# A change to a kernel

A Trainium2 kernel in raw Bass. Each change is traced through the code before it is run; then its result is given, and at the end why.

## The inputs

From the reference program:

~~~python
kernel_name = 'mk_cond_seq_d4_seqx_r4_98c09a'
~~~

The reference program's inputs, by name, type and shape:

~~~text
x: float32 [2, 1024, 256]
cond_1024: float32 [2, 256]
L0_cond_attention_weights: float32 [256, 16]
L0_cond_temperature: float32 [1, 1, 16]
L0_cond_values: float32 [256, 16, 64]
L0_cond_operator: float32 [1024, 256]
L0_cond_ff1: float32 [512, 256]
L0_cond_ff1_bias: float32 [1, 1, 256]
L0_cond_ff2: float32 [256, 256]
L0_cond_ff2_bias: float32 [1, 1, 256]
L0_cond_ln_gamma: float32 [256]
L0_cond_ln_beta: float32 [256]
L1_cond_norm1_w: float32 [256]
L1_cond_film1_w: float32 [256, 512]
L1_cond_film1_b: float32 [512]
L1_cond_q_w: float32 [256, 256]
L1_cond_q_b: float32 [256]
L1_cond_k_w: float32 [256, 256]
L1_cond_k_b: float32 [256]
L1_cond_v_w: float32 [256, 256]
L1_cond_v_b: float32 [256]
L1_cond_proj_w: float32 [256, 256]
L1_cond_proj_b: float32 [256]
L1_cond_norm2_w: float32 [256]
L1_cond_film2_w: float32 [256, 512]
L1_cond_film2_b: float32 [512]
L1_cond_mlp_w1: float32 [256, 1024]
L1_cond_mlp_b1: float32 [1024]
L1_cond_mlp_w2: float32 [1024, 256]
L1_cond_mlp_b2: float32 [256]
L2_cond_ln_g: float32 [256]
L2_cond_ln_b: float32 [256]
L2_cond_Wg: float32 [256, 256]
L2_cond_bg: float32 [256]
L2_cond_Wb: float32 [256, 256]
L2_cond_bb: float32 [256]
L2_cond_Wqkv: float32 [768, 256]
L2_cond_bqkv: float32 [768]
L2_cond_Wp: float32 [256, 256]
L2_cond_bp: float32 [256]
L2_cond_W1: float32 [1024, 256]
L2_cond_b1: float32 [1024]
L2_cond_W2: float32 [256, 1024]
L2_cond_b2: float32 [256]
L3_cond_W_ada: float32 [256, 256]
L3_cond_b_ada: float32 [256]
L3_cond_ln1_g: float32 [256]
L3_cond_ln1_b: float32 [256]
L3_cond_Wqkv: float32 [3072, 256]
L3_cond_qn_g: float32 [64]
L3_cond_qn_b: float32 [64]
L3_cond_kn_g: float32 [64]
L3_cond_kn_b: float32 [64]
L3_cond_Wout: float32 [256, 1024]
L3_cond_mlp_g: float32 [256]
L3_cond_mlp_b: float32 [256]
L3_cond_Wgate: float32 [8, 256]
L3_cond_fc1s: float32 [8, 1024, 256]
L3_cond_b1s: float32 [8, 1024]
L3_cond_fc2s: float32 [8, 256, 1024]
L3_cond_b2s: float32 [8, 256]
~~~

## The kernel

This version passes the check below. Parts that the changes do not touch are left out, as marked.

~~~python
from contextlib import ExitStack
import concourse.bass as bass
from concourse import mybir
F32 = mybir.dt.float32
BF16 = mybir.dt.bfloat16
F32R = mybir.dt.float32r
U32 = mybir.dt.uint32
ALU = mybir.AluOpType
ACT = mybir.ActivationFunctionType
AX = mybir.AxisListType
P = 128
B, S, D = 2, 1024, 256
# ... lines 13 to 17 left out
TC = C // P
# ... lines 19 to 85 left out
class Film:
# ... lines 87 to 111 left out
    def dve_gains(self, dve):
# ... lines 113 to 119 left out
        for i in range(2):
            for k in range(KF):
                dve.tensor_scalar(g["gain"][:, i, k, :], raw[:, i, k, :], 1.0, nw[i][:, k:k + 1],
                                  ALU.add, ALU.mult).then_inc(self.made, 1)
                dve.tensor_copy(g["shift"][:, i, k, :], raw[:, i, KF + k, :]).then_inc(self.made, 1)
# ... lines 125 to 266 left out
def layer0(nc, sems, g, w, w1, w2, w3):
    EPS_ATT, EPS_LN = 1e-30, 1e-6
    FT = H * 64 // P
    with Stage(nc, sems, "l0") as s:
# ... lines 271 to 304 left out
        (wload, awl, atts, attmax, attexp, attr, sel_m, selr, cum, rbs, cvs, rbc, ats, ops, opc, f1s, f1c, f2s,
         f2d, ch, lnd, pl, dens, los, stats, rstds, rload, whi, vlo, olo, chi, clo, ahi, alo, ohi, gained, shifted) = [s.sem(n) for n in (
             "weights", "aw", "att_scores", "att_max", "att_exp", "att_rows", "sel_made", "sel_rounded", "cumsum",
             "rb_sum", "cv_sum", "rb_copied", "at_made", "op_sum", "op_copied", "ff1_sum", "ff1_copied",
             "ff2_sum", "ff2_added", "dve_step", "normed", "pool_step", "weights_times_count", "weights_lo", "stats",
# ... lines 310 to 331 left out
        def _(pool):
# ... lines 333 to 355 left out
            def finish(c):
                for t in range(c * TC, (c + 1) * TC):
                    pool.wait_ge(lnd, t + 1)
                    pool.tensor_tensor(X[:, t, :], X[:, t, :], gam[:, :], ALU.mult).then_inc(gained, 1)
                    pool.wait_ge(gained, t + 1)
                    pool.tensor_tensor(X[:, t, :], X[:, t, :], bet[:, :], ALU.add).then_inc(shifted, 1)
# ... lines 362 to 364 left out
            for c in range(NC):
# ... lines 366 to 388 left out
                if c >= 1:
                    finish(c - 1)
            finish(NC - 1)
        @block.scalar
        def _(act):
# ... lines 394 to 423 left out
            for c in range(NC):
# ... lines 425 to 446 left out
                act.wait_ge(stats, c + 1)
# ... lines 448 to 535 left out
        def _(dve):
# ... lines 537 to 583 left out
            for c in range(NC):
# ... lines 585 to 623 left out
                dve.reciprocal(rstd[:, ts], rstd[:, ts]).then_inc(stats, 1)
# ... lines 625 to 628 left out
class NormTurn:
    def __init__(self, s, X, gain, shift, ident, banks, eps, mean=True, bufs=2, name="norm"):
        self.X, self.gain, self.shift, self.ident, self.banks = X, gain, shift, ident, banks
# ... lines 632 to 659 left out
    def act_root(self, act, c):
        act.wait_ge(self.inverse, c + 1)
        ts = slice(c * TC, (c + 1) * TC)
        act.activation(self.rstd[:, ts], self.rstd[:, ts], ACT.Sqrt).then_inc(self.root, 1)
    def dve_norm(self, dve, c):
        dve.wait_ge(self.root, c + 1)
        if c >= 2:
            dve.wait_ge(self.turned, (c - 1) * KF)
        for t in range(TC):
            tt = c * TC + t
            slot = self.xn[:, (c % 2) * TC + t, :]
            if self.mean:
                ins = dve.tensor_scalar(slot, self.X[:, tt, :], self.mv[:, tt, 0:1], self.rstd[:, tt:tt + 1],
                                        ALU.subtract, ALU.mult)
            else:
                ins = dve.tensor_scalar(slot, self.X[:, tt, :], self.rstd[:, tt:tt + 1], None, ALU.mult)
        ins.then_inc(self.normed, 1)
# ... lines 677 to 685 left out
    def act_scale(self, act, c):
        b = c * C // S
        for kf in range(KF):
            act.wait_ge(self.turned, c * KF + kf + 1)
            act.activation(self.out[:, c % self.bufs, kf, :], self.banks[kf][:, :], ACT.Identity,
                           bias=self.shift[:, kf, b:b + 1], scale=self.gain[:, kf, b:b + 1]).then_inc(self.ready, 1)
    def dve_start(self, dve):
        for c in range(2):
            self.dve_stats(dve, c)
            self.dve_norm(dve, c)
    def dve_next(self, dve, c):
        if c + 2 < NC:
            self.dve_norm(dve, c + 2)
        if c + 3 < NC:
            self.dve_stats(dve, c + 3)
    def act_start(self, act):
        self.act_root(act, 0)
        self.act_root(act, 1)
        self.act_scale(act, 0)
    def act_next(self, act, c):
        if c + 1 < NC:
            self.act_scale(act, c + 1)
        if c + 2 < NC:
            self.act_root(act, c + 2)
# ... lines 710 to 716 left out
def layer1_qkv(nc, sems, g, w, w2):
    with Stage(nc, sems, "l1qkv") as s:
# ... lines 719 to 724 left out
        nt = NormTurn(s, g["X"], g["gain"][:, 0], g["shift"][:, 0], g["ident"], bank[0:2], 1e-6, mean=False)
        kept, loaded, scaled, qks, qkc, vs, vc, qkh, qkl, vh, vl = (s.sem(n) for n in (
# ... lines 727 to 745 left out
        def _(act):
            nt.act_start(act)
            act.wait_ge(loaded, 96)
            act.activation(bqs[:, :], bq[:, :], ACT.Copy, scale=SC).then_inc(scaled, 1)
            act.wait_ge(scaled, 1)
# ... lines 751 to 764 left out
        def _(pe):
            nt.pe_turn(pe, 0)
            pe.wait_ge(loaded, 96)
            for c in range(NC):
# ... lines 769 to 779 left out
                for t in range(TC):
                    if c >= 1 and t % 2 == 0:
                        pe.wait_ge(vc, (c - 1) * TC + t + 2)
# ... lines 783 to 789 left out
        def _(dve):
# ... lines 791 to 793 left out
            def values(c):
# ... lines 795 to 797 left out
                for t in range(TC):
# ... lines 799 to 801 left out
                    dve.tensor_tensor(vf[:, t, :], bank[6 + t // 2][:, (t % 2) * D:(t % 2 + 1) * D],
                                      bv[:, :], ALU.add).then_inc(vc, 1)
                for t in range(TC):
                    dve.wait_ge(vc, c * TC + t + 1)
# ... lines 806 to 821 left out
def layer1_attention(nc, sems, g, w):
    with Stage(nc, sems, "l1att") as s:
# ... lines 824 to 848 left out
        def _(pe):
            use = [0]
            def turn(t):
                pe.wait_ge(exps, t + 1)
                for half in range(2):
                    if use[0] >= 2:
                        pe.wait_ge(emptied, use[0] - 1)
                    for i in range(TC):
                        mm = pe.transpose(ring[use[0] % 2][:, i * P:(i + 1) * P],
                                          prob[:, t % 2, (half * TC + i) * P:(half * TC + i + 1) * P], ident[:, :])
                    mm.then_inc(filled, 1)
                    use[0] += 1
# ... lines 861 to 884 left out
            for t in range(T + 1):
# ... lines 886 to 896 left out
                if t >= 1:
                    turn(t - 1)
# ... lines 899 to 902 left out
        def _(dve):
# ... lines 904 to 910 left out
            def residual(gr):
                if gr == 0:
                    dve.wait_ge(xbs, T)
                for half in range(2):
                    dve.wait_ge(filled, use[0] + 1)
                    for i in range(2):
                        t = gr * TC + half * 2 + i
                        ins = dve.scalar_tensor_tensor(X[:, t, :], ring[use[0] % 2][:, i * D:(i + 1) * D],
                                                       inv[:, t:t + 1], X[:, t, :], ALU.mult, ALU.add)
                    ins.then_inc(emptied, 1)
                    use[0] += 1
            for t in range(T + 1):
# ... lines 923 to 925 left out
                if t >= 1:
                    empty(t - 1)
                    if t % TC == 0:
# ... lines 929 to 932 left out
                        residual(gr)
# ... lines 934 to 959 left out
def layer1_mlp(nc, sems, g, w):
    F = 4 * D // P
    with Stage(nc, sems, "l1mlp") as s:
# ... lines 963 to 972 left out
        nt = NormTurn(s, X, g["gain"][:, 1], g["shift"][:, 1], g["ident"], bank[0:2], 1e-6, mean=False)
# ... lines 974 to 1003 left out
        def _(act):
# ... lines 1005 to 1009 left out
            nt.act_root(act, 0)
            high(range(2))
            nt.act_root(act, 1)
            nt.act_scale(act, 0)
            high(range(2, 4))
            for c in range(2, NC):
                nt.act_root(act, c)
# ... lines 1017 to 1065 left out
        def _(dve):
# ... lines 1067 to 1077 left out
            def residual(c):
                for t in range(c * TC, (c + 1) * TC):
                    dve.wait_ge(xbs, t + 1)
                    dve.wait_ge(downs, t // 2 + 1)
                    dve.tensor_tensor(X[:, t, :], bank[6 + t % TC // 2][:, (t % 2) * D:(t % 2 + 1) * D], xb[:, t, :],
                                      ALU.add).then_inc(downc, 1)
# ... lines 1084 to 1086 left out
            for c in range(NC):
                for j in range(F):
# ... lines 1089 to 1095 left out
                    if j == 4 and c + 2 < NC:
                        nt.dve_norm(dve, c + 2)
                if c >= 1:
                    residual(c - 1)
            residual(NC - 1)
class Heads:
# ... lines 1102 to 1104 left out
    def __init__(self, s, parts, V, out, ident, hd, vscale):
# ... lines 1106 to 1119 left out
        (self.scores, self.maxes, self.exps, self.invs, self.scaled, self.turned, self.emptied_d, self.emptied_a,
         self.outs, self.ocopied) = (s.sem(n) for n in (
             "scores", "maxes", "exps", "inverses", "scaled", "turned", "emptied_by_dve", "emptied_by_act",
# ... lines 1123 to 1163 left out
    def pe_program(self, pe):
# ... lines 1165 to 1176 left out
        def turn(g):
            pe.wait_ge(self.scaled, g + 1)
            self.need(pe, self.emptied_d, g)
            self.need(pe, self.emptied_a, g)
            for kk in range(TB):
                for half in range(2):
                    r = slice(half * P // 2, (half + 1) * P // 2)
                    mm = pe.transpose(self.ring[half][:, kk * P // 2:(kk + 1) * P // 2],
                                      self.prob[r, g % 4, kk * P:(kk + 1) * P], self.ident[r, r])
                    if kk == TB - 1:
                        mm.then_inc(self.turned, 1)
# ... lines 1188 to 1198 left out
        for g in range(TB * self.N + self.LAG + TB):
# ... lines 1200 to 1202 left out
            if 0 <= gt < TB * self.N:
                turn(gt)
# ... lines 1205 to 1219 left out
    def dve_program(self, dve):
        for g in range(TB * self.N + self.LAG):
# ... lines 1222 to 1227 left out
            if 1 <= g <= TB * self.N:
                q = (g - 1) % 4
                dve.wait_ge(self.exps, g)
                self.need(dve, self.scaled, g - 4)
# ... lines 1232 to 1252 left out
    def pool_program(self, pool):
        for g in range(TB * self.N):
            q = g % 4
            pool.wait_ge(self.invs, g + 1)
            pool.tensor_scalar(self.prob[:, q, :], self.prob[:, q, :], self.inv[:, q:q + 1], self.vscale,
                               ALU.mult, ALU.mult).then_inc(self.scaled, 1)
            if g >= self.ROUND and g % TB == 0 and (g - self.ROUND) // TB < self.side.PIECES:
                self.side.pool_split(pool, (g - self.ROUND) // TB)
class NarrowPairs:
# ... lines 1262 to 1267 left out
    def __init__(self, s, parts, V, out, ident, hd, vscale):
# ... lines 1269 to 1276 left out
        self.shift = s.sb("shift", [P, 4 * TB])
# ... lines 1278 to 1295 left out
    def sp_program(self, sp):
# ... lines 1297 to 1321 left out
        def place_shift(m):
            u = m % self.SLOTS
            sp.wait_ge(self.turned, m + 1)
            for h in range(2):
                for q in range(4):
                    r, row = 32 * q + h * 2 * TB, 64 * h + self.SPLIT
                    sp.dma_start(self.Q[row:row + 2, u, :].bitcast(F32).rearrange("a (t q w) -> a t q w", t=TB, q=4)[:, :, q, :],
                                 self.shift[r:r + 2 * TB, :]).then_inc(self.shifted, 16)
# ... lines 1330 to 1407 left out
    def dve_program(self, dve):
        for h in range(2):
            dve.memset(self.K[64 * h + 32:64 * h + 64, 0, :].bitcast(F32), 1.0).then_inc(self.ones, 1)
        for m in self.TURNS:
            for k in range(TB):
                mr, tr = self.ahead(m, k)
                if m == self.N - 2 and k == 4:
                    self.first.dve_inverse(dve, 0)
# ... lines 1416 to 1422 left out
                if tr == TB - 1:
# ... lines 1424 to 1432 left out
                    dve.transpose(self.shift[:, :], self.parts_nm[:, :].bitcast(F32)).then_inc(self.turned, 1)
# ... lines 1434 to 1472 left out
def layer2_qkv(nc, sems, g, w):
    HD = D // H
    with Stage(nc, sems, "l2qkv") as s:
# ... lines 1476 to 1481 left out
        nt = NormTurn(s, X, g["gain2"], g["shift2"], g["ident"], bank[0:2], 1e-5)
        sums, fulls, his, los, stored, vs, vc = (s.sem(n) for n in (
# ... lines 1484 to 1498 left out
        def _(act):
            nt.act_start(act)
            def qk(c):
                for n in range(4):
# ... lines 1503 to 1506 left out
                    act.activation(full[:, c % 2, n, :], bank[2 + n][:, :], ACT.Identity,
                                   bias=bc[:, m, i:i + 1]).then_inc(fulls, 1)
# ... lines 1509 to 1514 left out
        def _(pe):
            nt.pe_turn(pe, 0)
            for c in range(NC):
# ... lines 1518 to 1520 left out
                for n in range(4):
                    i, m = divmod(n, KF)
                    if c >= 1:
                        pe.wait_ge(fulls, (c - 1) * 4 + n + 1)
# ... lines 1525 to 1528 left out
                for t in range(TC):
                    if c >= 1 and t % 2 == 0:
                        pe.wait_ge(vc, (c - 1) * TC + t + 2)
# ... lines 1532 to 1538 left out
        def _(dve):
# ... lines 1540 to 1542 left out
            def split(c):
# ... lines 1544 to 1546 left out
                for n in range(4):
                    dve.wait_ge(fulls, c * 4 + n + 1)
# ... lines 1549 to 1552 left out
                for t in range(TC):
                    dve.wait_ge(vs, c * 2 + t // 2 + 1)
                    dve.tensor_tensor(V[:, b * H:(b + 1) * H, (c * TC + t) % TB, :],
                                      bank[6 + t // 2][:, (t % 2) * D:(t % 2 + 1) * D].rearrange("p (h d) -> p h d", h=H),
                                      bv, ALU.add).then_inc(vc, 1)
# ... lines 1558 to 1598 left out
def project_out(nc, sems, g, name, o):
    J, W = o.J, 32
    with Stage(nc, sems, name) as s:
# ... lines 1602 to 1606 left out
        tb = [s.ps(f"turned{kf}") for kf in range(KF)]
        lgb = s.ps("logits")
        zeroed, padded, his, los, sums, added, turned, xcopied, lgs, kept, back = (s.sem(n) for n in (
            "gate_zeros", "gate_weights", "out_hi", "out_lo", "sums", "added", "x_turned", "x_copied", "logits_made", "logits_kept", "logits_turned"))
# ... lines 1611 to 1624 left out
        def _(act):
            def copy(c):
                for kf in range(KF):
# ... lines 1628 to 1630 left out
                    act.activation(xT[:, c % 2, kf, :], tb[kf][:, :], ACT.Copy).then_inc(xcopied, 1)
# ... lines 1632 to 1641 left out
        def _(pe):
            def turn(c):
                pe.wait_ge(added, (c + 1) * TC)
                if c >= 1:
                    pe.wait_ge(xcopied, c * KF)
                for kf in range(KF):
                    for t in range(TC):
                        mm = pe.transpose(tb[kf][:, t * P:(t + 1) * P], X[:, c * TC + t, kf * P:(kf + 1) * P], ident[:, :])
                    mm.then_inc(turned, 1)
# ... lines 1651 to 1656 left out
            for c in range(NC):
                for t in range(TC):
                    n = c * 2 + t // 2
                    if n >= 4 and t % 2 == 0:
                        pe.wait_ge(added, (n - 3) * 2)
# ... lines 1662 to 1669 left out
                    if t == 1 and c >= 1:
                        turn(c - 1)
# ... lines 1672 to 1675 left out
            turn(NC - 1)
            logits(NC - 1)
            pe.wait_ge(kept, 1)
            for t in range(TC):
                mm = pe.transpose(tb[0][:, t * P:(t + 1) * P], byexpert[:, t * P:(t + 1) * P], ident[:, :])
            mm.then_inc(back, 1)
        @block.vector
        def _(dve):
# ... lines 1684 to 1692 left out
            for c in range(NC):
                for t in range(c * TC, (c + 1) * TC):
                    dve.wait_ge(sums, t // 2 + 1)
                    dve.tensor_tensor(X[:, t, :], bank[t // 2 % 4][:, (t % 2) * D:(t % 2 + 1) * D], X[:, t, :],
                                      ALU.add).then_inc(added, 1)
# ... lines 1698 to 1701 left out
            dve.wait_ge(back, 1)
            dve.tensor_copy(g["logits"][:, :, :].rearrange("p (c s) e -> p c s e", c=NC),
                            tb[0][:, :].rearrange("p (s c w) -> p c s w", s=TC, c=NC)[:, :, :, 0:E])
class ResultsL2:
    HD, J = D // H, KF
    SB = H * S // P
    def __init__(self, sems, g, out, w):
        (self.out, self.total), self.g, self.w = out, g, w
        V = g["V2"]
        early = V[:, 0:H, :, :].rearrange("p n t d -> p (n t d)")
        late = g["w2qkvT"]
        self.oT = [[early[:, i * C:(i + 1) * C] for i in range(4)],
                   [late[:, i * C:(i + 1) * C] for i in range(3)] + [g["l2_oT"][:, :]]]
        self.inv = V[:, H:2 * H, :, :].rearrange("p n t d -> p (n t d)").rearrange("p (c j w) -> p c j w", c=NC // B, j=self.J)
        self.bl, self.xbs = sems.sem("l2o_bias_loaded"), sems.sem("l2o_bias_added")
        self.sl, self.inverted, self.kept = ([sems.sem(f"l2o_{n}{b}") for b in range(B)] for n in ("sums", "inverted", "inverses_kept"))
        self.loaded, self.inv_loaded = ([sems.sem(f"l2o_{n}{c}") for c in range(NC)] for n in ("loaded", "inverses_loaded"))
        self.divided = sems.sem("l2o_divided")
    def flat(self, x, b):
        return x[b * H:(b + 1) * H, :].rearrange("n (a c) -> (n a) c", c=self.SB)
    def piece(self, c, j):
        b, i = c // (NC // B), c % (NC // B)
        return self.oT[b][i * self.J + j]
    def sp_bias(self, sp):
        sp.dma_start(self.g["br2p"][:, :], rows(self.w["bp"])).then_inc(self.bl, 16)
    def pool_bias(self, pool):
        X = self.g["X"]
        pool.wait_ge(self.bl, 16)
        for t in range(T):
            pool.tensor_tensor(X[:, t, :], X[:, t, :], self.g["br2p"][:, :], ALU.add).then_inc(self.xbs, 1)
    def sp_results(self, sp, b):
        sp.dma_start(self.g["l2_sums"][:, b, :], self.flat(self.total, b)).then_inc(self.sl[b], 16)
        for c in range(b * NC // B, (b + 1) * NC // B):
            n, at = P // self.HD, c * C % S
            for j in range(self.J):
                sp.dma_start(self.piece(c, j), self.out[b * H + j * n:b * H + (j + 1) * n, :, at:at + C]).then_inc(self.loaded[c], 16)
    def dve_inverse(self, dve, b):
        sm = self.g["l2_sums"][:, b, :]
        dve.wait_ge(self.sl[b], 16)
        dve.reciprocal(sm, sm).then_inc(self.inverted[b], 1)
    def sp_inverses(self, sp, b):
        sp.wait_ge(self.inverted[b], 1)
        sp.dma_start(self.flat(self.g["inverses"], b), self.g["l2_sums"][:, b, :]).then_inc(self.kept[b], 16)
        sp.wait_ge(self.kept[b], 16)
        for c in range(b * NC // B, (b + 1) * NC // B):
            if b == 1:
                sp.wait_ge(self.divided, NC // B * self.J)
            n, at = P // self.HD, c * C % S
            for j in range(self.J):
                src = self.g["inverses"][b * H + j * n:b * H + (j + 1) * n, at:at + C]
                sp.dma_start(self.inv[:, c % (NC // B), j, :],
                             src.unsqueeze(1).broadcast_to([n, self.HD, C])).then_inc(self.inv_loaded[c], 16)
    def dve_divide(self, dve, c):
        dve.wait_ge(self.loaded[c], 16 * self.J)
        dve.wait_ge(self.inv_loaded[c], 16 * self.J)
        for j in range(self.J):
            o = self.piece(c, j)
            dve.tensor_tensor(o, o, self.inv[:, c % (NC // B), j, :], ALU.mult).then_inc(self.divided, 1)
class NormTurnParts(NormTurn):
    def __init__(self, *args, **kw):
        super().__init__(*args, **kw)
        s, name = args[0], kw.get("name", "norm")
        self.parts = [s.sb(f"{name}_{n}", [P, self.bufs, KF, C], F32R) for n in ("hi", "lo")]
        self.written, self.split = s.sem(f"{name}_written"), s.sem(f"{name}_split")
    def act_scale(self, act, c):
        b = c * C // S
        if c >= self.bufs:
            act.wait_ge(self.split, (c - self.bufs + 1) * KF)
        for kf in range(KF):
            act.wait_ge(self.turned, c * KF + kf + 1)
            for to, sem in ((self.out[:, c % self.bufs, kf, :], self.written), (self.parts[0][:, c % self.bufs, kf, :], self.ready)):
                act.activation(to, self.banks[kf][:, :], ACT.Identity, bias=self.shift[:, kf, b:b + 1],
                               scale=self.gain[:, kf, b:b + 1]).then_inc(sem, 1)
    def dve_split(self, dve, c):
        for kf in range(KF):
            dve.wait_ge(self.written, c * KF + kf + 1)
            dve.wait_ge(self.ready, c * KF + kf + 1)
            dve.tensor_tensor(self.parts[1][:, c % self.bufs, kf, :], self.out[:, c % self.bufs, kf, :],
                              self.parts[0][:, c % self.bufs, kf, :].bitcast(F32), ALU.subtract).then_inc(self.split, 1)
    def wait_split(self, eng, c):
# ... lines 1782 to 1788 stand in the diff
        tb = s.ps("turns", (P, W))
        sumb = [s.ps(f"{n}_sum", (P, W)) for n in ("q", "k", "v")]
        nt = NormTurnParts(s, X, g["gain3"], g["shift3"], ident, [tb[:, kf * C:(kf + 1) * C] for kf in range(KF)], 1e-5)
        qk = s.sb("qk", [P, 2, 2 * W])
        sq = s.sb("sq", [P, 2 * W])
        xn = s.sb("xn", [P, 2 * W])
        ss, rstd = s.sb("ss", [P, 2, 2 * H]), s.sb("rstd", [P, 2, 2 * H])
        st2, mv2, rstd2 = s.sb("l2_st", [P, T, 6]), s.sb("l2_mv", [P, T, 2]), s.sb("l2_rstd", [P, T])
        heps = s.sb("head_eps", [P, 1])
        full = s.sb("full", [P, 2, W])
        vsb = s.sb("v", [P, 2, W])
        hi, lo = s.sb("hi", [P, 2, W], F32R), s.sb("lo", [P, 2, W], F32R)
        (sums, copied, squared, vs, vc, ch, inverse, root, normed, turned, fulls, his, los) = (s.sem(n) for n in (
            "qk_sum", "qk_copied", "squared", "v_sum", "v_copied", "chain", "inverse", "root", "normed", "turned",
            "full", "hi", "lo"))
        outs, added, ln2, inverse2, root2, scaled2, shifted2, done2, epsd = (s.sem(f"l2_{n}") for n in (
            "product", "added", "chain", "inverse", "root", "scaled", "shifted", "done", "head_eps"))
        stored, vstored = [s.sem(f"stored{i}") for i in range(2)], [s.sem(f"v_stored{i}") for i in range(2)]
        block = s.block()
        @block.sync
        def _(sp):
            o.sp_results(sp, 1)
            o.sp_inverses(sp, 1)
            for tt in range(T):
                b, at = tt // TB, tt % TB * P
                sp.wait_ge(vc, tt + 1)
                sp.dma_start(g["v3"][b, tt % TB, :, :], vsb[:, tt % 2, :]).then_inc(vstored[tt % 2], 16)
                for i in range(2):
                    for part, src, made in ((0, hi, his), (1, lo, los)):
                        sp.wait_ge(made, 2 * tt + i + 1)
                        sp.dma_start(g["q3k3"][i][part, b * H:(b + 1) * H, :, at:at + P].rearrange("(j a) d s -> (a d) j s", a=2),
                                     src[:, i, :].bitcast(F32).rearrange("p (j s) -> p j s", j=8)).then_inc(stored[i], 16)
            for i in range(2):
                sp.wait_ge(stored[i], T * 32)
                sp.wait_ge(vstored[i], T // 2 * 16)
        @block.tensor
        def _(pe):
            def turn(tt, i):
                n = 2 * tt + i
                pe.wait_ge(normed, tt + 1)
                if n >= 1:
                    pe.wait_ge(fulls, n)
                for j in range(8):
                    for h in range(2):
                        r = slice(h * P // 2, (h + 1) * P // 2)
                        mm = pe.transpose(tb[:, h * C + j * P // 2:h * C + (j + 1) * P // 2],
                                          xn[r, i * W + j * P:i * W + (j + 1) * P], ident[r, r])
                        if j == 7:
                            mm.then_inc(turned, 1)
            def out(c, bank):
                pe.wait_ge(o.divided, (c + 1) * J)
                for t in range(TC):
                    for jj in range(J):
                        mm = pe.matmul(bank[:, t * D:(t + 1) * D], o.piece(c, jj)[:, t * P:(t + 1) * P],
                                       wo[:, jj * D:(jj + 1) * D], start=jj == 0, stop=jj == J - 1)
                    if t % 2 == 1:
                        mm.then_inc(outs, 1)
# ... lines 1846 to 1858 stand in the diff
                        else:
                            pe.wait_ge(vc, tt)
                    for kf in range(KF):
                        for p_, (x, y) in enumerate(PASSES):
                            mm = pe.matmul(sumb[i][:, half * C:(half + 1) * C], nt.parts[x][:, c % 2, kf, t * P:(t + 1) * P],
                                           wp[y][:, (kf * 6 + j) * C:(kf * 6 + j + 1) * C],
                                           start=kf == 0 and p_ == 0, stop=kf == KF - 1 and p_ == 2)
                    if half:
                        mm.then_inc(sums if i < 2 else vs, 1)
# ... lines 1868 to 1882 stand in the diff
                turn(T - 1, i)
        @block.scalar
        def _(act):
            def root_l2(c):
                cs = slice(c * TC, (c + 1) * TC)
# ... lines 1888 to 1897 stand in the diff
                    act.wait_ge(stored[i], tt * 32)
                act.activation(hi[:, i, :], full[:, i, :], ACT.Copy).then_inc(his, 1)
            for tt in range(T):
                if tt in LATER:
                    if LATER[tt] >= 2:
                        act.wait_ge(vs, (LATER[tt] - 1) * TC)
                    nt.act_scale(act, LATER[tt])
                if tt >= 2:
                    act.wait_ge(normed, tt - 1)
                for i in range(2):
                    act.wait_ge(sums, tt * 2 + i + 1)
                    act.activation(qk[:, tt % 2, i * W:(i + 1) * W], sumb[i][:, :], ACT.Copy).then_inc(copied, 1)
                    if tt >= 1 and i == 0:
                        act.wait_ge(inverse, tt)
                    act.activation(sq[:, i * W:(i + 1) * W], sumb[i][:, :], ACT.Square).then_inc(squared, 1)
                if tt >= 1:
                    round_hi(tt - 1, 0)
                act.wait_ge(vs, tt + 1)
                if tt >= 2:
                    act.wait_ge(vstored[tt % 2], tt // 2 * 16)
                act.activation(vsb[:, tt % 2, :], sumb[2][:, :], ACT.Copy).then_inc(vc, 1)
                act.wait_ge(inverse, tt + 1)
                if tt == 0:
                    act.wait_ge(epsd, 1)
# ... lines 1922 to 1931 stand in the diff
        def _(dve):
            n = [0]
            def step(ins):
                n[0] += 1
                ins.then_inc(ch, 1)
                dve.wait_ge(ch, n[0])
            def scaled(tt, i):
                dve.wait_ge(turned, 2 * (2 * tt + i + 1))
                if tt >= 1:
                    dve.wait_ge(los, 2 * (tt - 1) + i + 1)
                dve.tensor_scalar(full[:, i, :].rearrange("p (j h q) -> p j h q", j=8, h=2),
                                  tb[:, :].rearrange("p (h j q) -> p j h q", h=2, j=8), g["headln"][:, 2 * i:2 * i + 1],
                                  g["headln"][:, 2 * i + 1:2 * i + 2], ALU.mult, ALU.add).then_inc(fulls, 1)
            def residual(c, bank):
                for t in range(TC):
                    tt = c * TC + t
                    dve.wait_ge(outs, tt // 2 + 1)
                    dve.tensor_tensor(X[:, tt, :], bank[:, t * D:(t + 1) * D], X[:, tt, :], ALU.add).then_inc(added, 1)
            steps = [0]
            def stats(c):
                cs = slice(c * TC, (c + 1) * TC)
                for t in range(c * TC, (c + 1) * TC):
                    dve.wait_ge(added, t + 1)
                    dve.bn_stats(st2[:, t, :], X[:, t, :]).then_inc(ln2, 1)
                for i, t in enumerate(range(c * TC, (c + 1) * TC)):
                    dve.wait_ge(ln2, steps[0] + i + 1)
                    dve.bn_aggr(mv2[:, t, :], st2[:, t, :]).then_inc(ln2, 1)
                dve.wait_ge(ln2, steps[0] + 2 * TC)
                dve.tensor_scalar(rstd2[:, cs], mv2[:, cs, 1], eps, None, ALU.add).then_inc(ln2, 1)
                steps[0] += 2 * TC + 1
                dve.wait_ge(ln2, steps[0])
                dve.reciprocal(rstd2[:, cs], rstd2[:, cs]).then_inc(inverse2, 1)
            def centre(c):
                if c >= 2:
                    dve.wait_ge(nt.turned, (c - 1) * KF)
                for t in range(TC):
                    tt = c * TC + t
                    dve.scalar_tensor_tensor(nt.xn[:, c % 2 * TC + t, :], X[:, tt, :], mv2[:, tt, 0:1],
                                             g["rgain2"][:, tt // TB, :], ALU.subtract, ALU.mult).then_inc(scaled2, 1)
            def finish(c):
                dve.wait_ge(root2, c + 1)
                for t in range(TC):
                    tt = c * TC + t
                    dve.wait_ge(scaled2, tt + 1)
                    dve.wait_ge(shifted2, tt + 1)
                    dve.scalar_tensor_tensor(X[:, tt, :], nt.xn[:, c % 2 * TC + t, :], rstd2[:, tt:tt + 1], X[:, tt, :],
                                             ALU.mult, ALU.add).then_inc(done2, 1)
# ... lines 1979 to 1998 stand in the diff
                    nt.dve_split(dve, LATER[tt])
                dve.wait_ge(squared, (tt + 1) * 2)
                dve.tensor_reduce(ss[:, u, :], sq[:, :].rearrange("p (n d) -> p n d", d=HD), AX.X, ALU.add).then_inc(inverse, 1)
                if tt >= 1:
                    scaled(tt - 1, 1)
                dve.wait_ge(root, tt + 1)
                step(dve.reciprocal(rstd[:, u, :], rstd[:, u, :]))
                dve.tensor_tensor(xn[:, :].rearrange("p (n d) -> p n d", d=HD),
# ... lines 2007 to 2027 stand in the diff
            pool.memset(heps[:, :], 1e-5).then_inc(epsd, 1)
            def shift(c):
                for t in range(c * TC, (c + 1) * TC):
                    pool.wait_ge(scaled2, t + 1)
                    pool.tensor_tensor(X[:, t, :], X[:, t, :], g["rshift2"][:, t // TB, :], ALU.add).then_inc(shifted2, 1)
# ... lines 2033 to 2040 stand in the diff
                    pool.wait_ge(his, 2 * tt + i + 1)
                    pool.tensor_tensor(lo[:, i, :], full[:, i, :], hi[:, i, :].bitcast(F32), ALU.subtract).then_inc(los, 1)
class ExpertWeights:
    F = 4 * D // P
    QW = 4
    def __init__(self, nc, sems, sb, w):
        self.w = w
        F = self.F
        self.n1, self.n2 = sb("moe_n1", [P, 2, KF * 4 * D]), sb("moe_n2", [P, 2, F * D])
        self.w1T = [sb(f"moe_w1T_{n}", [P, 2, KF * 4 * D], F32R) for n in ("hi", "lo")]
        self.w2T = [sb(f"moe_w2T_{n}", [P, 2, F * D], F32R) for n in ("hi", "lo")]
        self.loaded = [[sems.sem(f"moe_w{m + 1}_loaded{i}") for i in range(2)] for m in range(2)]
        self.high = [sems.sem(f"moe_w{m + 1}_hi") for m in range(2)]
        self.split = [sems.sem(f"moe_w{m + 1}_lo") for m in range(2)]
    def load(self, sp, e, m):
        if e >= 2:
            sp.wait_ge(self.split[m], (e - 1) * self.QW)
        dst, src = ((self.n1, "fc1T"), (self.n2, "fc2T"))[m]
        to = dst[:, e % 2, :].rearrange("p (k n) -> p k n", n=self.w[src].shape[2])
        sp.dma_start(to, self.w[src][e, :, :].rearrange("(k p) n -> p k n", p=P)).then_inc(self.loaded[m][e % 2], 16)
    def round_high(self, act, e, m, q):
        if q == 0:
            act.wait_ge(self.loaded[m][e % 2], 16 * (e // 2 + 1))
        act.activation(self.place(0, e, m, q), self.raw(e, m, q), ACT.Copy).then_inc(self.high[m], 1)
    def low(self, eng, e, m, q):
        eng.wait_ge(self.high[m], e * self.QW + q + 1)
        eng.tensor_tensor(self.place(1, e, m, q), self.raw(e, m, q), self.place(0, e, m, q).bitcast(F32),
                          ALU.subtract).then_inc(self.split[m], 1)
    def wait_split(self, eng, e, m):
        eng.wait_ge(self.split[m], (e + 1) * self.QW)
    def raw(self, e, m, q):
        return (self.n1, self.n2)[m][:, e % 2, q * C:(q + 1) * C]
    def place(self, part, e, m, q):
        return (self.w1T, self.w2T)[m][part][:, e % 2, q * C:(q + 1) * C]
def layer3_experts(nc, sems, g, w, out, ew):
    VALS = 6
    OHS = 2 * T
    STEPS = 15
    AHEAD = 3
    F, QW = ew.F, ew.QW
    PAIRS = F // 2
    with Stage(nc, sems, "choose") as s:
        X, ident = g["X"], g["ident"]
        bank = [s.ps(f"bank{i}") for i in range(6)]
        lb, cb = s.ps("logits"), s.ps("counts")
        y, spare = s.sb("y", [P, F, CAP]), s.sb("spare", [P, 2, KF * 2 * CAP])
        xn = s.sb("xn", [P, T, D])
        st, mv, rstd = s.sb("st", [P, T, 6]), s.sb("mv", [P, T, 2]), s.sb("rstd", [P, T])
        lg = s.sb("lg", [P, T, E])
        mx, tot = s.sb("mx", [P, T]), s.sb("tot", [P, T])
        gate = s.sb("gate", [P, E, T])
        same, below, tmp = s.sb("same", [P, P]), s.sb("below", [P, P]), s.sb("tmp", [P, P])
        G, gt, eq, rank, sel, pos = (s.sb(n, [P, P]) for n in ("G", "gt", "eq", "rank", "sel", "pos"))
        hit = spare[:, 0, 0:3 * P].rearrange("p (j q) -> p j q", j=3)
        zero = s.sb("zero", [P, P])
        cnt, off, need = s.sb("cnt", [P, 2]), s.sb("off", [P, 4]), s.sb("need", [P, 1])
        cnts, digit = s.sb("cnts", [P, 4]), s.sb("digit", [P, 4], U32)
        cur, cand, keep = s.sb("cur", [P, 1], U32), s.sb("cand", [P, 4], U32), s.sb("keep", [P, 4])
        posT = s.sb("posT", [P, E * T])
        slots = s.sb("slots", [P, P], BF16)
        above, posm = eq, gt
        valh = s.sb("val_halves", [P, E, T, CT, VALS], BF16)
        val = s.sb("val", [P, E, T, VALS], BF16)
        rest = s.sb("rest", [P, E, T])
        oh = s.sb("onehot", [P, OHS, P], BF16)
        nmean = s.sb("nmean", [P, T])
        part = s.sb("part", [P, 2, CT, VALS])
        (turned, copied, lgs, exped, summed, inverse, root, normed, made, ch, counts, cntd, gturned, posd, ohd, picked, vald,
         stored, ln, centred, split) = (s.sem(n) for n in (
             "turned", "copied", "logits_made", "exp", "gates_made", "inverse", "root", "normed", "masks_made", "chain",
             "counted", "counts_summed", "gates_turned", "pos_turned", "onehots", "picked", "values", "stored", "ln_chain", "centred",
             "gate_parts"))
        yodd = s.sem("y_hi_odd")
        indexed, halved = s.sem("indexed"), s.sem("values_by_half")
        idx, cgate = g["idx"], g["cgate"]
        b1, b2 = s.sb("b1", [P, E, F]), xn[:, T - E:T, :]
        tok = xn[:, 0:3 * CT, :].rearrange("p (u h) d -> p u h d", u=3)
        gT = spare[:, 0, :].rearrange("p (u k c) -> p u k c", u=2, k=KF)
        gp = [s.sb(f"gT_{n}", [P, 2, KF, CAP], F32R) for n in ("hi", "lo")]
        res = spare[:, 1, :].rearrange("p (u h d) -> p u h d", u=2, h=CT)
        yp = [s.sb(f"y_{n}", [P, 2, F, CAP], F32R) for n in ("hi", "lo")]
        tb, db = bank[0], bank[1]
# ... lines 2123 to 2218 left out
        def _(pe):
# ... lines 2220 to 2242 left out
            def tokens(e):
# ... lines 2244 to 2246 left out
                for kf in range(KF):
                    for h in range(CT):
                        mm = pe.transpose(tb[:, kf * CAP + h * P:kf * CAP + (h + 1) * P],
# ... lines 2250 to 2291 left out
        def _(act):
# ... lines 2293 to 2304 left out
            def tokens(e):
# ... lines 2306 to 2309 left out
                for kf in range(KF):
                    for to, sem in ((gT[:, e % 2, kf, :], gts), (gp[0][:, e % 2, kf, :], ghs)):
                        act.activation(to, tb[:, kf * CAP:(kf + 1) * CAP], ACT.Identity,
# ... lines 2313 to 2478 left out
def build(nc, d, out):
    w = [{short: d[f"L{i}_cond_{name}"] for short, name in SHORT[i].items()} for i in range(4)]
# ... lines 2481 to 2485 left out
    with ExitStack() as always:
# ... lines 2487 to 2493 left out
        sb(always, "shift", [P, 2, KF, B])
# ... lines 2495 to 2550 left out
def kernel(**inputs):
# ... lines 2552 to 2556 left out
    turned = {f"L{i}_cond_{name}" for i in range(4) for short, name in SHORT[i].items() if short.endswith("T")}
# ... lines 2558 to 2566 left out
~~~

## The check

Each version is built for the chip and then run in the instruction-level simulator with its race detector on. The run must end, and the outputs must be finite and agree with the reference within bounds. A version can fail by a data race, a semaphore race, a deadlock, NaN or inf, wrong values, a read of memory that it has not written, or a refusal by the build. The simulator fills memory that was never written with NaN and refuses most reads of bytes that still belong to an earlier tile.

## Change 1, to the kernel above

~~~diff
--- before.py
+++ after.py
@@ -1782,7 +1782,7 @@
         eng.wait_ge(self.split, (c + 1) * KF)
 def layer3_qkv(nc, sems, g, w, o):
     HD, W = 64, H * 64
-    OUT, LATER = {2: 2, 3: 3}, {1: 1, 7: 2, 9: 3}
+    OUT, LATER = {1: 2, 5: 3}, {2: 1, 6: 2, 10: 3}
     J, wo, eps = o.J, g["w2pT"], 1e-5
     with Stage(nc, sems, "l3qkv") as s:
         X, wp, ident = g["X"], (g["w3hi"], g["w3lo"]), g["ident"]
@@ -1846,13 +1846,15 @@
             out(0, sumb[0])
             out(1, sumb[1])
             nt.pe_turn(pe, 0)
-            pe.wait_ge(added, 2 * TC)
+            pe.wait_ge(added, TC)
             for tt in range(T):
                 c, t = divmod(tt, TC)
                 if t == 0:
                     nt.wait_split(pe, c)
                 for j in range(6):
                     i, half = divmod(j, 2)
+                    if tt == 0 and j == 2:
+                        pe.wait_ge(added, 2 * TC)
                     if tt >= 1 and half == 0:
                         if i < 2:
                             pe.wait_ge(squared, (tt - 1) * 2 + i + 1)
@@ -1868,15 +1870,15 @@
                     if j == 0 and tt in LATER:
                         pe.wait_ge(fulls, 2 * (tt - 1))
                         nt.pe_turn(pe, LATER[tt])
-                    if j == 0 and tt in OUT:
-                        pe.wait_ge(fulls, 2 * (tt - 1))
-                        out(OUT[tt], tb)
+                    if j == 1 and tt in OUT:
+                        pe.wait_ge(vc, tt)
+                        out(OUT[tt], sumb[2])
                     if tt >= 1 and j == 3:
                         if tt in LATER:
                             nt.wait_ready(pe, LATER[tt])
+                        turn(tt - 1, 0)
                         if tt in OUT:
                             pe.wait_ge(added, (OUT[tt] + 1) * TC)
-                        turn(tt - 1, 0)
                     if tt >= 1 and j == 4:
                         turn(tt - 1, 1)
             for i in range(2):
@@ -1888,10 +1890,9 @@
                 act.wait_ge(inverse2, c + 1)
                 act.activation(rstd2[:, cs], rstd2[:, cs], ACT.Sqrt).then_inc(root2, 1)
             root_l2(0)
-            root_l2(1)
             nt.act_root(act, 0)
             nt.act_scale(act, 0)
-            nt.act_root(act, 1)
+            root_l2(1)
             def round_hi(tt, i):
                 act.wait_ge(fulls, 2 * tt + i + 1)
                 if tt >= 1:
@@ -1922,10 +1923,12 @@
                 act.activation(rstd[:, tt % 2, :], ss[:, tt % 2, :], ACT.Sqrt, bias=heps[:, 0:1], scale=1.0 / HD).then_inc(root, 1)
                 if tt >= 1:
                     round_hi(tt - 1, 1)
-                if tt in (2, 3):
-                    root_l2(tt)
-                if tt in (5, 6):
-                    nt.act_root(act, tt - 3)
+                if tt == 0:
+                    nt.act_root(act, 1)
+                if tt in OUT:
+                    root_l2(OUT[tt])
+                if tt - 3 in OUT:
+                    nt.act_root(act, OUT[tt - 3])
             for i in range(2):
                 round_hi(T - 1, i)
         @block.vector
@@ -1979,20 +1982,19 @@
             def normed_in(c):
                 dve.wait_ge(done2, (c + 1) * TC)
                 nt.dve_stats(dve, c)
-            o.dve_inverse(dve, 1)
             residual(0, sumb[0])
             stats(0)
             centre(0)
+            finish(0)
+            normed_in(0)
+            o.dve_inverse(dve, 1)
+            nt.dve_norm(dve, 0)
             residual(1, sumb[1])
             stats(1)
-            finish(0)
-            normed_in(0)
+            nt.dve_split(dve, 0)
             centre(1)
-            nt.dve_norm(dve, 0)
             finish(1)
             normed_in(1)
-            nt.dve_split(dve, 0)
-            nt.dve_norm(dve, 1)
             for tt in range(T):
                 u = tt % 2
                 if tt in LATER:
@@ -2007,21 +2009,24 @@
                                   qk[:, u, :].rearrange("p (n d) -> p n d", d=HD),
                                   rstd[:, u, :].unsqueeze(2).broadcast_to([P, 2 * H, HD]), ALU.mult).then_inc(normed, 1)
                 if tt + 1 in OUT:
-                    residual(OUT[tt + 1], tb)
+                    residual(OUT[tt + 1], sumb[2])
                 scaled(tt, 0)
                 if tt == 0:
+                    nt.dve_norm(dve, 1)
                     o.dve_divide(dve, 2)
+                if tt == 3:
                     o.dve_divide(dve, 3)
-                if tt in (1, 2):
-                    stats(tt + 1)
-                if tt in (2, 3):
-                    centre(tt)
-                if tt in (3, 4):
-                    finish(tt - 1)
-                if tt in (4, 5):
-                    normed_in(tt - 2)
-                if tt in (5, 6):
-                    nt.dve_norm(dve, tt - 3)
+                for a, c in OUT.items():
+                    if tt == a - 1:
+                        stats(c)
+                    if tt == a:
+                        centre(c)
+                    if tt == a + 1:
+                        finish(c)
+                    if tt == a + 2:
+                        normed_in(c)
+                    if tt == a + 3:
+                        nt.dve_norm(dve, c)
             scaled(T - 1, 1)
         @block.gpsimd
         def _(pool):
@@ -2033,8 +2038,8 @@
             shift(0)
             shift(1)
             for tt in range(T):
-                if tt in (2, 3):
-                    shift(tt)
+                if tt - 1 in OUT:
+                    shift(OUT[tt - 1])
                 for i in range(2):
                     if tt >= 1:
                         pool.wait_ge(stored[i], tt * 32)
~~~

### Trace

1. The diff, in order.
 - `OUT` becomes {1: 2, 5: 3} and `LATER` becomes {2: 1, 6: 2, 10: 3}.
 - PE, before the loop: the first wait drops from `added` 2·TC to TC; `added` 2·TC is now awaited at tt 0, j 2.
 - PE, in the loop: `out(OUT[tt], ...)` moves from j 0 into `tb` to j 1 into `sumb[2]`, behind `vc` ≥ tt. The `added` wait follows `turn(tt - 1, 0)`.
 - ACT: `root_l2(1)` moves behind `act_scale(act, 0)`; `act_root(1)` moves into tt 0; the later roots follow `OUT`.
 - DVE, before the loop: chunk 0 is finished and normed before chunk 1; `dve_inverse(1)` comes later; `dve_norm(1)` leaves.
 - DVE, in the loop: `residual` reads `sumb[2]`; `dve_norm(1)` and `dve_divide(2)` run at tt 0 and `dve_divide(3)` at tt 3; the chunk steps are keyed to `OUT`.
 - Pool: `shift(OUT[tt - 1])` replaces `shift(tt)` at 2 and 3.

2. Constants. The definition of C is left out. `tb[:, h * C + j * P//2 ...]` with j to 7 needs 8·64 = 512 columns per half, so C = 512, TC = 4 and NC = 2048/512 = 4, with T = 16. KF = D/P = 2 and `J = KF` = 2 in `ResultsL2`. With H = 16, W = 1024, so `tb` and the three `sumb` take 4 KiB each per partition, two banks each and eight in all. No allocation changes.

3. Bank sharing at `sumb[0]` and `sumb[1]`. Could PE overwrite `sumb[0]` at tt 0 before DVE has read the product of chunk 0? `residual(0, sumb[0])` increments `added` four times, and PE waits for `added` ≥ 4 before j 0. The j = 2 and 3 matmuls write `sumb[1]`; the new wait `added` ≥ 8 at j 2 covers `residual(1, sumb[1])`. Both banks are closed by those waits.

4. Bank sharing at `sumb[2]`. At tt 1, j 1, `pe.wait_ge(vc, tt)` asks for 1, which ACT posts after copying `sumb[2]` of tile 0 into `vsb`. The out matmuls then write it, and DVE reads it in `residual(2, sumb[2])`. The v matmuls of tile 1 start at j 4, after `pe.wait_ge(added, 12)` at j 3. At tt 5 the values are `vc` ≥ 5 and `added` ≥ 16. The 1024 columns hold four tiles of D = 256. This reuse is ordered on both sides.

5. DVE, before the loop. `residual(0)` takes `outs` 1 and 2. `stats(0)` posts `inverse2` 1; ACT's `root_l2(0)` posts `root2` 1. `centre(0)` posts `scaled2` 1 to 4, Pool's `shift(0)` answers with `shifted2` 1 to 4, and `finish(0)` consumes both. `normed_in(0)` waits for `done2` ≥ 4. `dve_norm(0)` needs `root` ≥ 1 from `act_root(0)`, which ACT issues second.
 `dve_split(0)` needs `written` from `act_scale(0)`, which needs PE's `pe_turn(0)`; PE reaches it after `out(0)` and `out(1)`, not after anything from `residual(1)`. ACT then runs `root_l2(1)`, whose `inverse2` ≥ 2 comes from `stats(1)`, ahead of the split on DVE. So no circle appears before the loop, given `divided` = 4 for `out(1)`. The calls that divide chunks 0 and 1 are in left-out lines; they are unchanged.

6. The first trip of the DVE loop. At tt 0, `squared` ≥ 2 and `root` ≥ 1 come from ACT; the normalised tile goes to `xn` and posts `normed` 1. Next is `if tt + 1 in OUT:`. With tt = 0, tt + 1 = 1 is a key, so DVE enters `residual(2, sumb[2])`. Its first tile is tt = 8, and it waits with `dve.wait_ge(outs, tt // 2 + 1)`, that is `outs` ≥ 5.

7. Who posts `outs` 5? `out(0)` and `out(1)` post 1 to 4. The fifth comes from `out(2, sumb[2])` at PE's tt 1, j 1. That function begins with `pe.wait_ge(o.divided, (c + 1) * J)`, which is `divided` ≥ 6 for c = 2.

8. Can `divided` be 6 by then? The increment is in `dve_divide`, J = 2 per chunk. Chunks 0 and 1 bring 4; `sp_inverses(1)` itself waits for `divided` ≥ `NC // B * self.J` = 4 before it loads the inverses of batch 1. The chunk 2 call is `o.dve_divide(dve, 2)` under `if tt == 0:`, below `scaled(tt, 0)`, and so below the residual of the same trip. Its inputs cannot exist earlier either: `inv_loaded[2]` follows `inverted[1]`, posted by `dve_inverse(1)` in this stage's DVE preamble, and no printed division lies between that and step 6.

9. Is there a way round? The Trainium skill's PSUM page says VectorE's queue is strict FIFO, so the division cannot overtake the blocked residual. PE is held at `divided` ≥ 6, hence never posts `outs` 5; DVE is held at `outs` ≥ 5, hence never divides chunk 2. Under the former `OUT` the key was 2, so this residual came at tt 1, one trip after both divisions. The new key moved it ahead of its own producer.

10. The rest. Chunk 3 would be consistent: `dve_divide(3)` at tt 3 precedes `residual(3)` at tt 4. Pool at tt 2 shifts chunk 2 after `centre(2)` at tt 1. ACT's `root_l2(2)` at tt 1 follows `stats(2)` at tt 0. These are not reached.

11. Weighing. The bank moves of steps 3 and 4 are ordered, and no race stands out in the printed preamble. The circle between `outs` ≥ 5 and `divided` ≥ 6 depends on no timing and closes on the first trip of the loop. The forecast is a hang in the third layer's projection stage.

Verdict before the run: it deadlocks (chance of passing: 3 in 100).

### Result

The version deadlocked.

~~~text
DeadlockException: Deadlock detected!
simulate(): machine quiescent with 62 timeline(s) still parked — deadlock:
  core 0 I-10517: parked on SemWait { wait: SyncWait { sync_type: semaphore, id: 176, ant_name: Some("l3qkv_hi"), wait_mode: sem_ge_imm, wait_value: Some(1), wait_reg: None }, receive_overhead_ns: 0 }
  core 0 I-10761: parked on SemWait { wait: SyncWait { sync_type: semaphore, id: 129, ant_name: Some("l2o_divided"), wait_mode: sem_ge_imm, wait_value: Some(6), wait_reg: None }, receive_overhead_ns: 29 }
  core 0 I-11999: parked on SemWait { wait: SyncWait { sync_type: semaphore, id: 165, ant_name: Some("l3qkv_qk_sum"), wait_mode: sem_ge_imm, wait_value: Some(4), wait_reg: None }, receive_overhead_ns: 8 }
[cut]
~~~

## Trying a fix

Steps 6 to 9 found it: the message's `l2o_divided` ≥ 6 is PE's wait in `out(2, sumb[2])`. Its `l3qkv_qk_sum` ≥ 4 is ACT at tt 1, i 1, behind PE. Chunk 2 must be divided before its residual; moving that call keeps the new `OUT`.

~~~diff
--- before.py
+++ after.py
@@ -2009,4 +2009,6 @@
                                   qk[:, u, :].rearrange("p (n d) -> p n d", d=HD),
                                   rstd[:, u, :].unsqueeze(2).broadcast_to([P, 2 * H, HD]), ALU.mult).then_inc(normed, 1)
+                if tt == 0:
+                    o.dve_divide(dve, 2)
                 if tt + 1 in OUT:
                     residual(OUT[tt + 1], sumb[2])
@@ -2014,5 +2016,4 @@
                 if tt == 0:
                     nt.dve_norm(dve, 1)
-                    o.dve_divide(dve, 2)
                 if tt == 3:
                     o.dve_divide(dve, 3)
~~~

The division needs only the loads and inverses that SP issues before its loop, so `divided` reaches 6 and PE can post `outs` 5 and 6. Chunk 3 already divides at tt 3, before its residual at tt 4. No count or allocation changes. The risk is a second fault behind the hang: the shared `nt.xn` slots or the Pool shift at tt 2 and 6. Recounted, both appear ordered; left-out lines keep some doubt. Chance of passing: 86 in 100.

The patched version passed the check.

The run confirms that dividing chunk 2 ahead of its residual ends the hang, and the check found no second fault behind it; the patched version was not run on a chip. The patch cures the fault by moving one call and keeps the new `OUT`, `LATER` and bank moves. Chunk 3 needs no mending.

## Why change 1 failed

The deciding rule comes from the code: a queue must not wait for an increment that another queue can post only after work standing behind that wait. Before the change the key was 2, so both divisions at tt 0 preceded the residual at tt 1. A chip would hang as well (not run), since the Trainium skill's PSUM page makes VectorE's queue strict FIFO.

The trace in hindsight. The forecast of the trace was right, and steps 6 to 9 decided it.

Step 8 noted that the division also lies below `scaled(tt, 0)` but did not follow it. That call waits for `turned` ≥ 2, posted at PE's j 3 behind `out(2)`, so moving the residual just below the division would have left a second circle. The patched version lifts the division above both.

The divisions of chunks 0 and 1 rest on left-out lines, as step 5 says. The wait value 6 shows PE past `out(0)` and `out(1)`, which settles that count. The ordering of the `sumb[2]` reuse in step 4 was not reached by the first run; the patched version ran through it and passed with the race detector on.

To carry over. When a change moves a wait earlier in its queue, list what its semaphore chain needs and check that nothing in that chain stands behind the wait in the same queue, or behind another wait that only work held up by it can satisfy.
